# A change to a kernel

A Trainium2 kernel in raw Bass. Each change is traced through the code before it is run; then its result is given, and at the end why.

## The inputs

From the reference program:

~~~python
kernel_name = 'mk_seq_preln_d1_jaxref_r4_71f852'
_drawn_inputs = setup_inputs
def setup_inputs(seed: int=0):
    np.random.seed(seed)
    _w = jnp.asarray
    def _L0_attn_setup():
        import jax, jax.numpy as jnp
        import numpy as np
        D_MODEL = 256
        N_HEADS = 16
        D_K = D_MODEL // N_HEADS
        SEQ = 1024
        BATCH = 2
        LOCAL_WINDOW = 128
        SCALE = 1.0 / float(np.sqrt(D_K))
        INIT = 1.0 / float(np.sqrt(D_MODEL))
        def _local_mask(seq_len: int) -> jnp.ndarray:
            i = jnp.arange(seq_len)[:, None]
            j = jnp.arange(seq_len)[None, :]
            return (j <= i) & (j >= i - LOCAL_WINDOW)
        key = jax.random.key(seed)
        ks = jax.random.split(key, 9)
        mk = lambda k: jax.random.normal(k, (D_MODEL, D_MODEL), dtype=jnp.float32) * INIT
        return {'x': jax.random.normal(ks[0], (BATCH, SEQ, D_MODEL), dtype=jnp.float32), 'Wq': mk(ks[1]), 'bq': jnp.zeros((D_MODEL,), jnp.float32), 'Wk': mk(ks[2]), 'bk': jnp.zeros((D_MODEL,), jnp.float32), 'Wv': mk(ks[3]), 'bv': jnp.zeros((D_MODEL,), jnp.float32), 'Wo': mk(ks[4]), 'bo': jnp.zeros((D_MODEL,), jnp.float32)}
    _L0_attn_in = _L0_attn_setup()
    def _L0_ffn_setup():
        import jax, jax.numpy as jnp
        import numpy as np
        key = jax.random.key(seed)
        kx, kw = jax.random.split(key)
        x = jax.random.normal(kx, (32, 1024, 256), dtype=jnp.float32)
        weight = jax.random.normal(kw, (256, 256), dtype=jnp.float32) * 0.01
        return {'x': x, 'weight': weight}
    _L0_ffn_in = _L0_ffn_setup()
    _d = {'L0_attn_x': _L0_attn_in['x'], 'L0_attn_Wq': _L0_attn_in['Wq'], 'L0_attn_bq': _L0_attn_in['bq'], 'L0_attn_Wk': _L0_attn_in['Wk'], 'L0_attn_bk': _L0_attn_in['bk'], 'L0_attn_Wv': _L0_attn_in['Wv'], 'L0_attn_bv': _L0_attn_in['bv'], 'L0_attn_Wo': _L0_attn_in['Wo'], 'L0_attn_bo': _L0_attn_in['bo'], 'L0_ffn_weight': _L0_ffn_in['weight']}
    _x0 = _d['L0_attn_x']
    _d['L0_attn_x'] = jax.random.normal(jax.random.fold_in(jax.random.key(seed), 1), (8, 1024, 256), dtype=_x0.dtype)
    del _x0
    return _d
def setup_inputs(seed=0):
    import zlib
    import numpy as np
    out = dict(_drawn_inputs(seed))
    spreads = {'L0_attn_bq': (0.0, 0.539),
     'L0_attn_bk': (0.0, 0.8),
     'L0_attn_bv': (0.0, 0.1),
     'L0_attn_bo': (0.0, 0.1)}
    factors = {}
    for name, (base, spread) in spreads.items():
        noise = np.random.default_rng([zlib.crc32(name.encode()), seed]).standard_normal(out[name].shape)
        drawn = base * np.exp(spread * noise) if base else spread * noise
        out[name] = jnp.asarray(drawn.astype(out[name].dtype))
    for name, factor in factors.items():
        out[name] = (out[name] * factor).astype(out[name].dtype)
    return out
~~~

## The kernel

This version passes the check below. Parts that the changes do not touch are left out, as marked.

~~~python
from contextlib import ExitStack
import concourse.bass as bass
from concourse import mybir
F32 = mybir.dt.float32
F32R = mybir.dt.float32r
BF16 = mybir.dt.bfloat16
ACT = mybir.ActivationFunctionType
ALU = mybir.AluOpType
AX = mybir.AxisListType
P = 128
H = 16
DK = 16
D = H * DK
C = D // P
HB = H // C
TILES = 8
PAIRS = TILES // 2
ROWS = TILES * P
QB = 32
WIN = QB + P
SCALE = 0.25
EPS = 1e-5
SPREAD = 1e-9
# ... lines 24 to 28 left out
def build(nc, x, wq_t, wk_t, wv_t, wo_t, wf_t, bq_c, bk_c, bv_c, bo_r, out):
# ... lines 30 to 35 left out
    with ExitStack() as ctx:
# ... lines 37 to 42 left out
        w_hi = {n: sb(f"wh_{n}", [P, C, D], F32R) for n in "qkvo"}
        w_lo = {n: sb(f"wl_{n}", [P, C, D], F32R) for n in "qkvo"}
        w_sign = sb("w_sign", [P, C, D], F32R)
        bq = sb("bq", [P, C])
        bk = sb("bk", [P, C])
# ... lines 48 to 52 left out
        ones = sb("ones", [P, P])
# ... lines 54 to 62 left out
        xt_hi = sb("xt_hi", [P, C, 2 * P], F32R)
        xt_lo = sb("xt_lo", [P, C, 2 * P], F32R)
        q_hi = sb("q_hi", [P, C, 2 * P], F32R)
        q_lo = sb("q_lo", [P, C, 2 * P], F32R)
        q_16 = sb("q_16", [P, C, 2 * P], BF16)
        k_hi = sb("k_hi", [P, C, 2 * P], F32R)
        k_lo = sb("k_lo", [P, C, 2 * P], F32R)
        k_16 = sb("k_16", [P, C, 2 * P], BF16)
# ... lines 71 to 75 left out
        vsum = sb("vsum", [P, D])
# ... lines 77 to 85 left out
        ct_hi = sb("ct_hi", [P, C, P], F32R)
        ct_lo = sb("ct_lo", [P, C, P], F32R)
# ... lines 88 to 98 left out
        t2_hi = sb("t2_hi", [P, C, P], F32R)
        t2_lo = sb("t2_lo", [P, C, P], F32R)
# ... lines 101 to 103 left out
        ga = bank("ga")
        gb = bank("gb")
        gc = bank("gc")
# ... lines 107 to 109 left out
        q_stacked = [sem("q_stacked0"), sem("q_stacked1")]
        k_stacked = [sem("k_stacked0"), sem("k_stacked1")]
# ... lines 112 to 114 left out
        settled = {e: sem(f"settled_{n}") for n, e in (("sp", nc.sync.engine), ("pool", nc.gpsimd.engine), ("dve", nc.vector.engine))}
# ... lines 116 to 123 left out
        t1_filled, xt_hi_done, xt_lo_done = map(sem, ("t1_filled", "xt_hi_done", "xt_lo_done"))
        q_filled, q_hi_done, q_16_done, q_lo_done = map(sem, ("q_filled", "q_hi_done", "q_16_done", "q_lo_done"))
        k_filled, k_hi_done, k_16_done, k_lo_done = map(sem, ("k_filled", "k_hi_done", "k_16_done", "k_lo_done"))
        v_filled, v_done, vsum_step = map(sem, ("v_filled", "v_done", "vsum_step"))
        cb_filled, cb_step, br_filled, brow_done = map(sem, ("cb_filled", "cb_step", "br_filled", "brow_done"))
# ... lines 129 to 134 left out
        pv_filled, u_done = map(sem, ("pv_filled", "u_done"))
        ut_filled, rden_done, cx_done = map(sem, ("ut_filled", "rden_done", "cx_done"))
        ct_filled, ct_hi_done, ct_lo_done = map(sem, ("ct_filled", "ct_hi_done", "ct_lo_done"))
        op_filled, xb_done, x2_done, bn2_done, mv2_done = map(sem, ("op_filled", "xb_done", "x2_done", "bn2_done", "mv2_done"))
        ve2_done, rs2_done, xn2_done = map(sem, ("ve2_done", "rs2_done", "xn2_done"))
        t2_filled, t2_hi_done, t2_lo_done = map(sem, ("t2_filled", "t2_hi_done", "t2_lo_done"))
        ff_filled, y_done = map(sem, ("ff_filled", "y_done"))
        def wait(eng, s, n):
            if not isinstance(n, int) or n > 0:
                eng.wait_ge(s, n)
# ... lines 145 to 147 left out
        def halves(t):
            return t % 2, t // 2
        def parts(b, t):
            def tile(shift):
                bb, tt = b + (t + shift) // TILES, (t + shift) % TILES
# ... lines 153 to 155 left out
            def pair(shift):
# ... lines 157 to 159 left out
                bb, pp = b + n // TILES, n // 2 % PAIRS
# ... lines 161 to 163 left out
            if isinstance(b, int) and b > LAST:
                now = None
            else:
                now = (b, t)
            return now, {"nm": tile(2), "mx": tile(3), "pv": tile(-1), "xr": tile(-2), "op": tile(-3), "ff": tile(-4),
                         "tqv": pair(5), "k": pair(4), "ln": pair(6), "load": pair(7)}
# ... lines 170 to 181 left out
        def _(sp):
            def load_x(b, p):
                i, n = halves(p)
                wait(sp, xn_done, PAIRS * b + p - 1)
                settle(sp, b)
                sp.dma_start(xs[:, i], x_pair[b, p]).then_inc(x_loaded[i], 16)
            def stack(b, p, hi, lo, b16, stack_, max_, shift, order, hi_done, lo_done, b16_done, stacked):
                i, _ = halves(p)
                cols = slice(2 * P * p, 2 * P * (p + 1))
                g = PAIRS * b + p
                wait(sp, sc_filled, SC_FILLS * (TILES * (b - 1) + 2 * p + 2))
                settle(sp, b)
                sp.wait_ge(hi_done, g + 1)
                sp.wait_ge(lo_done, g + 1)
                sp.wait_ge(b16_done, g + 1)
                settle(sp, g)
                for c in range(C):
                    for r, part in enumerate(order):
                        src = (hi, lo)[part]
                        at = 64 * c + DK * r
                        sp.dma_start(stack_[at:at + DK, :, cols].bitcast(F32),
                                     src[:, c, :].bitcast(F32)).then_inc(stacked[i], 16)
                    sp.dma_start(max_[64 * c:64 * c + DK, :, shift + 2 * P * p:shift + 2 * P * (p + 1)],
                                 b16[:, c, :]).then_inc(stacked[i], 16)
            def stack_q(b, p):
                stack(b, p, q_hi, q_lo, q_16, q_stack, q_max, 0, (0, 0, 1), q_hi_done, q_lo_done, q_16_done, q_stacked)
            def stack_k(b, p):
                stack(b, p, k_hi, k_lo, k_16, k_stack, k_max, P, (0, 1, 0), k_hi_done, k_lo_done, k_16_done, k_stacked)
            def stack_nmax(b, t):
                i, _ = halves(t)
                sp.wait_ge(nm_done, TILES * b + t + 1)
                settle(sp, b)
# ... lines 214 to 217 left out
            def load_xr(b, t):
                i, _ = halves(t)
                wait(sp, x2_done, TILES * b + t - 1)
                settle(sp, b)
                sp.dma_start(xr[:, i], x_tile[b, t]).then_inc(xr_loaded[i], 16)
            def slot(b, t):
                now, part = parts(b, t)
# ... lines 225 to 234 left out
                if part["ff"]:
                    bb, tt = part["ff"]
                    i, _ = halves(tt)
                    sp.wait_ge(y_done, TILES * bb + tt + 1)
                    settle(sp, bb)
                    sp.dma_start(y_tile[bb, tt], x2[:, i]).then_inc(y_stored[i], 16)
            load_x(0, 0)
            load_x(0, 1)
            sp.wait_ge(memset_done, 4)
# ... lines 244 to 256 left out
        def _(pool):
# ... lines 258 to 314 left out
            def add_biases(b, t):
# ... lines 316 to 318 left out
                g.tensor_tensor(xr[:, i], xr[:, i], brow[:, :], ALU.add).then_inc(xb_done, 1)
            def rsqrt2(b, t):
# ... lines 321 to 323 left out
                g.tensor_scalar(ve2[:, :], mv2[:, 1:2], EPS, None, ALU.add).then_inc(ve2_done, 1)
                pool.wait_ge(ve2_done, n + 1)
                g.tensor_tensor(rs2[:, :], ve2[:, :], half[:, 0:1], ALU.pow).then_inc(rs2_done, 1)
            def slot(b, t):
                now, part = parts(b, t)
# ... lines 329 to 347 left out
        def _(act):
            a = nc.scalar
            for n, w in zip("qkvof", (wq_t, wk_t, wv_t, wo_t, wf_t)):
                act.dma_start(w_raw[n], w.rearrange("(c p) n -> p c n", p=P)).then_inc(w_loaded[n], 16)
                if n == "q":
                    for dst, src in ((bq, bq_c), (bk, bk_c), (bv, bv_c), (bo, bo_r)):
                        act.dma_start(dst[:, :], src).then_inc(b_loaded, 16)
            for n in "qkvo":
                act.wait_ge(w_loaded[n], 16)
                a.activation(w_hi[n][:, :, :], w_raw[n], ACT.Copy).then_inc(w_hi_done, 1)
            act.wait_ge(b_loaded, 64)
            def xt_part(b, p):
                n = PAIRS * b + p
                act.wait_ge(t1_filled, n + 1)
# ... lines 362 to 368 stand in the diff
                    j = (p - 1) % 2
                    bb, pp = (b, p - 1) if p else (b - 1, PAIRS - 1)
                    act.wait_ge(stacked[j], 128 * (PAIRS // 2 * bb + pp // 2 + 1))
                for c in range(C):
                    last = a.activation(hi[:, c, :], gc[:, 2 * P * c:2 * P * (c + 1)], ACT.Identity, bias=bias[:, c:c + 1])
# ... lines 374 to 379 stand in the diff
                wait(act, pv_filled, TILES * (b - 1) + 2 * p + 2)
                wait(act, vsum_step, TILES * b)
                a.activation(v_ones[:, 2 * p:2 * p + 2, :, 0:DK],
                             gc[:, :].rearrange("p (t h d) -> p t h d", t=2, h=H), ACT.Copy).then_inc(v_done, 1)
            def exp(b, t, f):
                n = TILES * b + t
                q = 2 * P if t < TILES - 1 else P
                act.wait_ge(sc_filled, SC_FILLS * n + f + 1)
                if f == 0:
                    wait(act, pv_filled, n - 1)
                    if isinstance(n, int) and n == 0:
                        act.wait_ge(w_lo_done, 4)
                        act.wait_ge(w_sign_done, 2)
                a.activation(prob[:, t % 2, 2 * f:2 * f + 2, 0:q],
                             sc_bank[f % 2][:, :].rearrange("p (h q) -> p h q", h=2)[:, :, 0:q],
                             ACT.Exp, scale=SCALE).then_inc(exp_done, 1)
            def nmax_part(b, t):
                i, m = halves(t)
                n = TILES * b + t
                act.wait_ge(nm_filled, n + 1)
                wait(act, nmax_stacked[i], 32 * (TILES // 2 * b + m))
                a.activation(nmax_t[:, i, :], gb[0:H, 0:P], ACT.Copy).then_inc(nm_done, 1)
            def slot(b, t):
                now, part = parts(b, t)
                if now:
# ... lines 405 to 414 stand in the diff
                    bb, tt = part["ff"]
                    n = TILES * bb + tt
                    act.wait_ge(t2_filled, n + 1)
                    wait(act, ff_filled, n)
                    a.activation(t2_hi[:, :, :], gb[:, 0:D].rearrange("p (c q) -> p c q", c=C), ACT.Copy).then_inc(t2_hi_done, 1)
# ... lines 420 to 428 stand in the diff
                    bb, tt = part["op"]
                    n = TILES * bb + tt
                    act.wait_ge(ct_filled, n + 1)
                    wait(act, op_filled, n)
                    a.activation(ct_hi[:, :, :], gb[:, 0:D].rearrange("p (c q) -> p c q", c=C), ACT.Copy).then_inc(ct_hi_done, 1)
# ... lines 434 to 458 stand in the diff
            run(act, slot)
        @block.vector
        def _(dve):
            v = nc.vector
            v.memset(q_stack[:, :, :].bitcast(F32), 0.0).then_inc(memset_done, 1)
# ... lines 464 to 467 left out
            v.memset(ones[:, :], 1.0)
            def stats1(b, p):
                i, m = halves(p)
                n = PAIRS * b + p
                dve.wait_ge(x_loaded[i], 16 * (PAIRS // 2 * b + m + 1))
                wait(dve, mv1_done, n)
                for j in range(2):
                    last = v.bn_stats(st1[:, j], xs[:, i, j])
                last.then_inc(bn1_done, 1)
                dve.wait_ge(bn1_done, n + 1)
                wait(dve, xn_done, n)
                settle(dve, n)
                for j in range(2):
                    last = v.bn_aggr(mv1[:, j], st1[:, j])
                last.then_inc(mv1_done, 1)
            def norm1(b, p):
                i, _ = halves(p)
                n = PAIRS * b + p
                dve.wait_ge(rs1_done, n + 1)
                wait(dve, t1_filled, n)
                for j in range(2):
                    last = v.tensor_scalar(xn[:, j], xs[:, i, j], mv1[:, j, 0:1], rs1[:, j:j + 1],
                                           ALU.subtract, ALU.mult)
                last.then_inc(xn_done, 1)
            def norm2(b, t):
                i, _ = halves(t)
                n = TILES * b + t
                dve.wait_ge(rs2_done, n + 1)
                wait(dve, t2_filled, n)
                v.tensor_scalar(xn2[:, :], x2[:, i], mv2[:, 0:1], rs2[:, :],
                                ALU.subtract, ALU.mult).then_inc(xn2_done, 1)
            def xt_part(b, p):
                n = PAIRS * b + p
                dve.wait_ge(xt_hi_done, n + 1)
                v.tensor_tensor(xt_lo[:, :, :], gc[:, :].rearrange("p (c q) -> p c q", c=C),
                                xt_hi[:, :, :].bitcast(F32), ALU.subtract).then_inc(xt_lo_done, 1)
            def qk_part(b, p, hi, lo, bias, hi_done, lo_done):
                dve.wait_ge(hi_done, PAIRS * b + p + 1)
                for c in range(C):
# ... lines 507 to 512 stand in the diff
                dve.wait_ge(mx_filled, n + 1)
                if f == 0:
                    wait(dve, nm_filled, TILES * b + t - 1)
                h0 = HB * rg + heads[0]
                v.tensor_reduce(nmax[:, t % 2, h0:h0 + len(heads)],
                                mx_bank[:, 0:WIN * len(heads)].rearrange("p (h k) -> p h k", k=WIN),
                                AX.X, ALU.max, negate=True).then_inc(mx_done, 1)
            def normalise(b, t):
                n = TILES * b + t
                dve.wait_ge(ut_filled, n + 1)
                ut = ga[:, :].rearrange("p (h e) -> p h e", h=H)
                v.reciprocal(rden[:, :], ut[:, :, DK]).then_inc(rden_done, 1)
                dve.wait_ge(rden_done, n + 1)
                wait(dve, ct_filled, n)
                v.tensor_tensor(cx[:, :, :], ut[:, :, 0:DK], rden[:, :].unsqueeze(2).broadcast_to([P, H, DK]),
                                ALU.mult).then_inc(cx_done, 1)
            def spread_bias(b):
                dve.wait_ge(cb_filled, b + 1)
                wait(dve, xb_done, TILES * b)
                for c in range(C):
                    last = v.tensor_scalar(cb[:, c, :], gc[:, P * c:P * (c + 1)], SPREAD, bvs[:, c:c + 1], ALU.mult, ALU.add)
                last.then_inc(cb_step, 1)
                dve.wait_ge(cb_step, 3 * b + 1)
                wait(dve, br_filled, b)
                v.tensor_copy(cb_hi[:, :, :], cb).then_inc(cb_step, 1)
                dve.wait_ge(cb_step, 3 * b + 2)
                v.tensor_tensor(cb_lo[:, :, :], cb, cb_hi[:, :, :].bitcast(F32), ALU.subtract).then_inc(cb_step, 1)
            def bias_row(b):
                dve.wait_ge(br_filled, b + 1)
                v.tensor_tensor(brow[:, :], gc[:, 0:D], bo[:, :], ALU.add).then_inc(brow_done, 1)
            def slot(b, t):
# ... lines 544 to 555 stand in the diff
                    bb, tt = part["ff"]
                    n = TILES * bb + tt
                    dve.wait_ge(t2_hi_done, n + 1)
                    v.tensor_tensor(t2_lo[:, :, :], gb[:, 0:D].rearrange("p (c q) -> p c q", c=C),
                                    t2_hi[:, :, :].bitcast(F32), ALU.subtract).then_inc(t2_lo_done, 1)
# ... lines 561 to 573 stand in the diff
                    dve.wait_ge(ct_hi_done, n + 1)
                    v.tensor_tensor(ct_lo[:, :, :], gb[:, 0:D].rearrange("p (c q) -> p c q", c=C),
                                    ct_hi[:, :, :].bitcast(F32), ALU.subtract).then_inc(ct_lo_done, 1)
                if part["ff"]:
                    bb, tt = part["ff"]
                    i, _ = halves(tt)
# ... lines 580 to 594 stand in the diff
                    n = TILES * bb + tt
                    dve.wait_ge(op_filled, n + 1)
                    wait(dve, y_stored[i], 16 * (TILES // 2 * bb + m))
                    dve.wait_ge(xb_done, n + 1)
                    v.tensor_tensor(x2[:, i], ga[:, 0:D], xr[:, i], ALU.add).then_inc(x2_done, 1)
                    dve.wait_ge(x2_done, n + 1)
                    wait(dve, mv2_done, n)
                    v.bn_stats(st2[:, :], x2[:, i]).then_inc(bn2_done, 1)
                    dve.wait_ge(bn2_done, n + 1)
# ... lines 604 to 609 stand in the diff
                                ALU.subtract).then_inc(w_lo_done, 1)
            stats1(0, 0)
            split_w(0, "q")
            norm1(0, 0)
            for i, n in enumerate("kvo"):
                split_w(i + 1, n)
            dve.wait_ge(b_loaded, 64)
            v.scalar_tensor_tensor(bvs[:, :], bv[:, :], ROWS * SPREAD, bv[:, :], ALU.mult, ALU.add).then_inc(bvs_done, 1)
# ... lines 618 to 626 stand in the diff
            v.tensor_scalar(w_neg, w_raw["f"], 0.0, None, ALU.is_lt).then_inc(w_sign_done, 1)
# ... lines 628 to 639 stand in the diff
                row_max(0, 2, f)
            dve.wait_ge(bvs_done, 1)
            run(dve, slot)
        @block.tensor
        def _(pe):
            mm = nc.tensor.matmul
            def products(dst, terms):
                terms = [(l(c), r(c)) for l, r in terms for c in range(C)]
                for j, (l, r) in enumerate(terms):
                    last = mm(dst, l, r, start=j == 0, stop=j == len(terms) - 1)
                return last
            def t1(b, p):
                n = PAIRS * b + p
                pe.wait_ge(xn_done, n + 1)
                if p == 0:
                    wait(pe, brow_done, b)
                else:
                    wait(pe, k_lo_done, n)
                for c in range(C):
                    for j in range(2):
# ... lines 660 to 688 stand in the diff
                if f == 0 and t % 2 == 0:
                    i, m = halves(t // 2)
                    pe.wait_ge(q_stacked[i], 128 * (PAIRS // 2 * b + m + 1))
                    pe.wait_ge(k_stacked[i], 128 * (PAIRS // 2 * b + m + 1))
                wait(pe, mx_done, n)
                dst = mx_bank[:, 0:WIN * len(heads)].rearrange("p (h k) -> p h k", k=WIN)
                hs = slice(0, len(heads))
                if t == 0:
                    mm(dst, ident16[:, :], window0[:, hs, :], start=True, stop=False, skip_group_check=True)
                else:
                    mm(dst[:, :, 0:QB], ident16[:, :], window[:, hs, 0:QB], start=True, stop=False, skip_group_check=True)
                    mm(dst[:, :, P:WIN], ident16[:, :], window[:, hs, P:WIN], start=False, stop=False, skip_group_check=True)
                for j, h in enumerate(heads):
                    for blk in range(P // QB):
                        at = P * t + QB * blk
                        last = mm(mx_bank[QB * blk:QB * (blk + 1), WIN * j:WIN * (j + 1)],
                                  q_max[64 * rg:64 * rg + DK, h, at:at + QB],
                                  k_max[64 * rg:64 * rg + DK, h, at:at + WIN],
                                  start=False, stop=j == len(heads) - 1, skip_group_check=True)
                last.then_inc(mx_filled, 1)
            def turn_max(b, t):
                n = TILES * b + t
                pe.wait_ge(mx_done, MXF * (n + 1))
                wait(pe, ct_lo_done, n - 5)
                wait(pe, nm_done, n)
                nc.tensor.transpose(gb[0:H, 0:P], nmax[:, t % 2, :], ident[:, :]).then_inc(nm_filled, 1)
            def scores(b, t, f):
                n = TILES * b + t
                if f == 0:
                    for tt in ((0, 1) if t == 0 else (t + 1,) if t < TILES - 1 else ()):
                        i, m = halves(tt)
                        pe.wait_ge(nmax_stacked[i], 32 * (TILES // 2 * b + m + 1))
                wait(pe, exp_done, SC_FILLS * n + f - 1)
                q = 2 * P if t < TILES - 1 else P
                for j in range(2):
                    rg, h = divmod(2 * f + j, HB)
                    last = mm(sc_bank[f % 2][:, 2 * P * j:2 * P * j + q],
                              k_stack[64 * rg:64 * rg + SUMS, h, P * t:P * (t + 1)],
                              q_stack[64 * rg:64 * rg + SUMS, h, P * t:P * t + q], start=True, stop=True)
                last.then_inc(sc_filled, 1)
            def prob_v(b, t, f):
                n = TILES * b + t
                cg, nxt = divmod(f, 2)
                if nxt and t == TILES - 1:
# ... lines 733 to 738 stand in the diff
                for j in range(4):
                    h = 4 * cg + j
                    last = mm(pv_bank[(t + nxt) % 2][32 * j:32 * (j + 1), P * cg:P * (cg + 1)],
                              v_ones[:, t, h, :], prob[:, t % 2, h, P * nxt:P * (nxt + 1)],
                              start=cg == 0 and (nxt == 1 or t == 0), stop=cg == 3 and not nxt, skip_group_check=True)
                if f == (7 if t < TILES - 1 else 6):
                    last.then_inc(pv_filled, 1)
            def turn_u(b, t):
                n = TILES * b + t
                pe.wait_ge(u_done, n + 1)
                wait(pe, x2_done, n)
                for cg in range(4):
                    last = nc.tensor.transpose(ga[:, P * cg:P * (cg + 1)], u[:, t % 2, P * cg:P * (cg + 1)], ident[:, :])
                last.then_inc(ut_filled, 1)
            def turn_c(b, t):
                n = TILES * b + t
                pe.wait_ge(cx_done, n + 1)
                wait(pe, t2_lo_done, n)
                if isinstance(n, int) and n == 0:
                    pe.wait_ge(nm_done, 6)
                flat = cx[:, :, :].rearrange("p h d -> p (h d)")
                for c in range(C):
                    last = nc.tensor.transpose(gb[:, P * c:P * (c + 1)], flat[:, P * c:P * (c + 1)], ident[:, :])
                last.then_inc(ct_filled, 1)
            def o_proj(dst, hi, lo):
                return products(dst, [(lambda c: hi[:, c, :], lambda c: w_hi["o"][:, c, :]),
                                      (lambda c: hi[:, c, :], lambda c: w_lo["o"][:, c, :]),
                                      (lambda c: lo[:, c, :], lambda c: w_hi["o"][:, c, :])])
            def turn_x2(b, t, later):
                n = TILES * b + t
                pe.wait_ge(xn2_done, n + 1)
                if later:
                    pe.wait_ge(nm_done, n + 7)
                else:
                    pe.wait_ge(ct_lo_done, n + 1)
# ... lines 774 to 882 stand in the diff
            for f in range(MXF):
                max_scores(0, 2, f)
            pe.wait_ge(w_sign_done, 2)
            run(pe, slot)
def kernel(L0_attn_x, L0_attn_Wq, L0_attn_bq, L0_attn_Wk, L0_attn_bk, L0_attn_Wv, L0_attn_bv, L0_attn_Wo,
# ... lines 888 to 891 left out
    def by_place(w):
        w = np.asarray(w)
        return w.reshape(C, HB, DK, -1).transpose(0, 2, 1, 3).reshape(D, -1)
# ... lines 895 to 915 left out
~~~

## The check

Each version is built for the chip and then run in the instruction-level simulator with its race detector on. The run must end, and the outputs must be finite and agree with the reference within bounds. A version can fail by a data race, a semaphore race, a deadlock, NaN or inf, wrong values, a read of memory that it has not written, or a refusal by the build. The simulator fills memory that was never written with NaN and refuses most reads of bytes that still belong to an earlier tile. The race detector takes semaphore waits and drains, with what follows from them, as order. Queue order serves between TensorE's matmuls and transposes, except in the row-tile case below; on another engine it does not order a compute instruction's write after an earlier compute instruction's read, whatever the distance. It also counts as data races, when nothing orders them, two engines on one PSUM bank and 32-partition quadrant, reads included; two matmuls from different row tiles of one tiling mode into one bank and quadrant; and two Pool instructions in which different Q7 cores both read or both write the same 16 partitions, the cores being counted from each operand's start partition. A wait on an engine's compute instruction covers its earlier compute instructions. Most reads of SBUF or PSUM bytes last written under another tensor's name are refused, padding included.

## Change 1, to the kernel above

~~~diff
--- before.py
+++ after.py
@@ -362,7 +362,6 @@
                 wait(act, k_filled, n)
                 a.activation(xt_hi[:, :, :], gc[:, :].rearrange("p (c q) -> p c q", c=C), ACT.Copy).then_inc(xt_hi_done, 1)
             def qk_part(b, p, filled, hi, b16, bias, hi_done, b16_done, stacked):
-                i, _ = halves(p)
                 n = PAIRS * b + p
                 act.wait_ge(filled, n + 1)
                 if not isinstance(n, int) or n > 0:
@@ -374,6 +373,10 @@
                 last.then_inc(hi_done, 1)
                 act.wait_ge(hi_done, n + 1)
                 a.activation(b16[:, :, :], hi[:, :, :].bitcast(F32), ACT.Copy).then_inc(b16_done, 1)
+            def q_part(b, p):
+                qk_part(b, p, q_filled, q_hi, q_16, bq, q_hi_done, q_16_done, q_stacked)
+            def k_part(b, p):
+                qk_part(b, p, k_filled, k_hi, k_16, bk, k_hi_done, k_16_done, k_stacked)
             def v_part(b, p):
                 n = PAIRS * b + p
                 act.wait_ge(v_filled, n + 1)
@@ -405,10 +408,10 @@
                     exp(b, t, 0)
                 if part["nm"]:
                     nmax_part(*part["nm"])
-                if now:
-                    exp(b, t, 1)
                 if part["tqv"]:
                     xt_part(*part["tqv"])
+                if now:
+                    exp(b, t, 1)
                 if now:
                     exp(b, t, 2)
                 if part["ff"]:
@@ -420,9 +423,9 @@
                 if now:
                     exp(b, t, 3)
                 if part["tqv"]:
-                    qk_part(*part["tqv"], q_filled, q_hi, q_16, bq, q_hi_done, q_16_done, q_stacked)
+                    q_part(*part["tqv"])
                 if part["k"]:
-                    qk_part(*part["k"], k_filled, k_hi, k_16, bk, k_hi_done, k_16_done, k_stacked)
+                    k_part(*part["k"])
                 if now:
                     exp(b, t, 4)
                 if part["op"]:
@@ -434,25 +437,24 @@
                 if now:
                     exp(b, t, 5)
                     exp(b, t, 6)
+                    exp(b, t, 7)
                 if part["pv"]:
                     bb, tt = part["pv"]
                     n = TILES * bb + tt
                     act.wait_ge(pv_filled, n + 1)
                     wait(act, ut_filled, n - 1)
                     a.activation(u[:, tt % 2, :], pv_bank[tt % 2][:, :], ACT.Copy).then_inc(u_done, 1)
-                if now:
-                    exp(b, t, 7)
                 if part["tqv"]:
                     v_part(*part["tqv"])
             def project(b, p):
                 xt_part(b, p)
-                qk_part(b, p, q_filled, q_hi, q_16, bq, q_hi_done, q_16_done, q_stacked)
+                q_part(b, p)
                 v_part(b, p)
             act.wait_ge(memset_done, 5)
             project(0, 0)
-            qk_part(0, 0, k_filled, k_hi, k_16, bk, k_hi_done, k_16_done, k_stacked)
+            k_part(0, 0)
             project(0, 1)
-            qk_part(0, 1, k_filled, k_hi, k_16, bk, k_hi_done, k_16_done, k_stacked)
+            k_part(0, 1)
             nmax_part(0, 0)
             project(0, 2)
             nmax_part(0, 1)
@@ -507,6 +509,10 @@
                     last = v.scalar_tensor_tensor(lo[:, c, :], gc[:, 2 * P * c:2 * P * (c + 1)], bias[:, c:c + 1],
                                                   hi[:, c, :].bitcast(F32), ALU.add, ALU.subtract)
                 last.then_inc(lo_done, 1)
+            def q_part(b, p):
+                qk_part(b, p, q_hi, q_lo, bq, q_hi_done, q_lo_done)
+            def k_part(b, p):
+                qk_part(b, p, k_hi, k_lo, bk, k_hi_done, k_lo_done)
             def row_max(b, t, f):
                 rg, heads = MX_FILLS[f]
                 n = MXF * (TILES * b + t) + f
@@ -544,12 +550,12 @@
                 now, part = parts(b, t)
                 if part["op"]:
                     normalise(*part["op"])
+                if part["tqv"]:
+                    xt_part(*part["tqv"])
+                if part["mx"]:
+                    row_max(*part["mx"], 0)
                 if part["ff"]:
                     norm2(*part["ff"])
-                if part["mx"]:
-                    row_max(*part["mx"], 0)
-                if part["tqv"]:
-                    xt_part(*part["tqv"])
                 if part["mx"]:
                     row_max(*part["mx"], 1)
                 if part["ff"]:
@@ -561,13 +567,11 @@
                 if part["mx"]:
                     row_max(*part["mx"], 2)
                 if part["tqv"]:
-                    qk_part(*part["tqv"], q_hi, q_lo, bq, q_hi_done, q_lo_done)
+                    q_part(*part["tqv"])
                 if part["k"]:
-                    qk_part(*part["k"], k_hi, k_lo, bk, k_hi_done, k_lo_done)
+                    k_part(*part["k"])
                 if part["mx"]:
                     row_max(*part["mx"], 3)
-                if part["ln"]:
-                    stats1(*part["ln"])
                 if part["op"]:
                     bb, tt = part["op"]
                     n = TILES * bb + tt
@@ -580,15 +584,15 @@
                     dve.wait_ge(ff_filled, TILES * bb + tt + 1)
                     v.tensor_tensor(x2[:, i], ga[:, 0:D], x2[:, i], ALU.add).then_inc(y_done, 1)
                 if part["ln"]:
-                    norm1(*part["ln"])
+                    stats1(*part["ln"])
                 if part["mx"]:
                     row_max(*part["mx"], 4)
+                if part["ln"]:
+                    norm1(*part["ln"])
                 if now and t == 2:
                     spread_bias(b)
                 if part["mx"]:
                     row_max(*part["mx"], 5)
-                if now and t == 2:
-                    bias_row(b)
                 if part["op"]:
                     bb, tt = part["op"]
                     i, m = halves(tt)
@@ -604,6 +608,8 @@
                     wait(dve, xn2_done, n)
                     settle(dve, n)
                     v.bn_aggr(mv2[:, :], st2[:, :]).then_inc(mv2_done, 1)
+                if now and t == 2:
+                    bias_row(b)
             def split_w(i, n):
                 dve.wait_ge(w_hi_done, i + 1)
                 v.tensor_tensor(w_lo[n][:, :, :], w_raw[n], w_hi[n][:, :, :].bitcast(F32),
@@ -618,9 +624,9 @@
             stats1(0, 1)
             norm1(0, 1)
             xt_part(0, 0)
-            qk_part(0, 0, q_hi, q_lo, bq, q_hi_done, q_lo_done)
+            q_part(0, 0)
             stats1(0, 2)
-            qk_part(0, 0, k_hi, k_lo, bk, k_hi_done, k_lo_done)
+            k_part(0, 0)
             norm1(0, 2)
             dve.wait_ge(w_loaded["f"], 16)
             v.tensor_scalar(w_pos, w_raw["f"], 0.0, None, ALU.is_gt)
@@ -628,12 +634,12 @@
             dve.wait_ge(w_sign_done, 1)
             v.tensor_tensor(w_sign[:, :, :], w_pos, w_neg, ALU.subtract).then_inc(w_sign_done, 1)
             xt_part(0, 1)
-            qk_part(0, 1, q_hi, q_lo, bq, q_hi_done, q_lo_done)
-            qk_part(0, 1, k_hi, k_lo, bk, k_hi_done, k_lo_done)
+            q_part(0, 1)
+            k_part(0, 1)
             for f in range(MXF):
                 row_max(0, 0, f)
             xt_part(0, 2)
-            qk_part(0, 2, q_hi, q_lo, bq, q_hi_done, q_lo_done)
+            q_part(0, 2)
             for f in range(MXF):
                 row_max(0, 1, f)
             for f in range(MXF):
@@ -660,29 +666,32 @@
                         last = nc.tensor.transpose(gc[:, 2 * P * c + P * j:2 * P * c + P * (j + 1)],
                                                    xn[:, j, P * c:P * (c + 1)], ident[:, :])
                 last.then_inc(t1_filled, 1)
-            def qk(b, p, w, filled):
-                for m in range(C):
-                    cols = slice(P * m, P * (m + 1))
-                    last = products(gc[:, 2 * P * m:2 * P * (m + 1)],
-                                    [(lambda c: w_hi[w][:, c, cols], lambda c: xt_hi[:, c, :]),
-                                     (lambda c: w_hi[w][:, c, cols], lambda c: xt_lo[:, c, :]),
-                                     (lambda c: w_lo[w][:, c, cols], lambda c: xt_hi[:, c, :])])
-                last.then_inc(filled, 1)
-            def q_proj(b, p):
-                pe.wait_ge(xt_lo_done, PAIRS * b + p + 1)
-                qk(b, p, "q", q_filled)
-            def v_proj(b, p):
-                pe.wait_ge(q_lo_done, PAIRS * b + p + 1)
-                for j in range(2):
-                    rows = slice(P * j, P * (j + 1))
-                    last = products(gc[:, D * j:D * (j + 1)],
-                                    [(lambda c: xt_hi[:, c, rows], lambda c: w_hi["v"][:, c, :]),
-                                     (lambda c: xt_hi[:, c, rows], lambda c: w_lo["v"][:, c, :]),
-                                     (lambda c: xt_lo[:, c, rows], lambda c: w_hi["v"][:, c, :])])
-                last.then_inc(v_filled, 1)
-            def k_proj(b, p):
-                pe.wait_ge(v_done, PAIRS * b + p + 1)
-                qk(b, p, "k", k_filled)
+            def qk(m, w, filled):
+                cols = slice(P * m, P * (m + 1))
+                last = products(gc[:, 2 * P * m:2 * P * (m + 1)],
+                                [(lambda c: w_hi[w][:, c, cols], lambda c: xt_hi[:, c, :]),
+                                 (lambda c: w_hi[w][:, c, cols], lambda c: xt_lo[:, c, :]),
+                                 (lambda c: w_lo[w][:, c, cols], lambda c: xt_hi[:, c, :])])
+                if m == C - 1:
+                    last.then_inc(filled, 1)
+            def q_proj(b, p, m):
+                if m == 0:
+                    pe.wait_ge(xt_lo_done, PAIRS * b + p + 1)
+                qk(m, "q", q_filled)
+            def v_proj(b, p, j):
+                if j == 0:
+                    pe.wait_ge(q_lo_done, PAIRS * b + p + 1)
+                rows = slice(P * j, P * (j + 1))
+                last = products(gc[:, D * j:D * (j + 1)],
+                                [(lambda c: xt_hi[:, c, rows], lambda c: w_hi["v"][:, c, :]),
+                                 (lambda c: xt_hi[:, c, rows], lambda c: w_lo["v"][:, c, :]),
+                                 (lambda c: xt_lo[:, c, rows], lambda c: w_hi["v"][:, c, :])])
+                if j == 1:
+                    last.then_inc(v_filled, 1)
+            def k_proj(b, p, m):
+                if m == 0:
+                    pe.wait_ge(v_done, PAIRS * b + p + 1)
+                qk(m, "k", k_filled)
             def max_scores(b, t, f):
                 rg, heads = MX_FILLS[f]
                 n = MXF * (TILES * b + t) + f
@@ -733,6 +742,9 @@
                     return
                 if f == 0:
                     pe.wait_ge(prob_masked, 2 * n + 1)
+                    if t == 0:
+                        wait(pe, u_done, n - 1)
+                if f == 1:
                     wait(pe, u_done, n)
                 if f == 4:
                     pe.wait_ge(prob_masked, 2 * n + 2)
@@ -774,109 +786,123 @@
                 for c in range(C):
                     last = nc.tensor.transpose(gb[:, P * c:P * (c + 1)], xn2[:, P * c:P * (c + 1)], ident[:, :])
                 last.then_inc(t2_filled, 1)
+            def second_layer(b, t, later):
+                n = TILES * b + t
+                pe.wait_ge(t2_lo_done, n + 1)
+                if later:
+                    pe.wait_ge(cx_done, n + 2)
+                else:
+                    pe.wait_ge(x2_done, n + 1)
+                products(ga[:, 0:D], [(lambda c: t2_hi[:, c, :], lambda c: w_sign[:, c, :]),
+                                      (lambda c: t2_lo[:, c, :], lambda c: w_sign[:, c, :])]).then_inc(ff_filled, 1)
+            def sum_bias(b):
+                pe.wait_ge(vsum_step, TILES * (b + 1))
+                pe.wait_ge(k_lo_done, PAIRS * (b + 1))
+                for c in range(C):
+                    last = mm(gc[:, P * c:P * (c + 1)], vsum[:, P * c:P * (c + 1)], ones[:, :], start=True, stop=True)
+                last.then_inc(cb_filled, 1)
+            def out_proj(b, t):
+                n = TILES * b + t
+                pe.wait_ge(ct_lo_done, n + 1)
+                wait(pe, y_done, n)
+                o_proj(ga[:, 0:D], ct_hi, ct_lo).then_inc(op_filled, 1)
             def slot(b, t):
                 now, part = parts(b, t)
+                op, ff, tqv, k, mx, pv = (part[n] for n in ("op", "ff", "tqv", "k", "mx", "pv"))
                 if now:
                     scores(b, t, 0)
-                if part["pv"]:
-                    prob_v(*part["pv"], 0)
-                if part["op"]:
-                    turn_u(*part["op"])
                 if part["nm"]:
                     turn_max(*part["nm"])
-                if part["mx"]:
-                    max_scores(*part["mx"], 0)
+                if tqv:
+                    t1(*tqv)
+                if op:
+                    turn_u(*op)
+                if mx:
+                    max_scores(*mx, 0)
+                if pv:
+                    prob_v(*pv, 0)
                 if now:
                     scores(b, t, 1)
-                if part["pv"]:
-                    prob_v(*part["pv"], 1)
-                if part["tqv"]:
-                    t1(*part["tqv"])
-                if part["mx"]:
-                    max_scores(*part["mx"], 1)
+                if k:
+                    k_proj(*k, 0)
+                if mx:
+                    max_scores(*mx, 1)
+                if pv:
+                    prob_v(*pv, 1)
                 if now:
                     scores(b, t, 2)
-                if part["pv"]:
-                    prob_v(*part["pv"], 2)
-                if part["ff"]:
-                    turn_x2(*part["ff"], part["nm"])
-                if part["mx"]:
-                    max_scores(*part["mx"], 2)
+                if ff:
+                    turn_x2(*ff, part["nm"])
+                if tqv:
+                    q_proj(*tqv, 0)
+                if mx:
+                    max_scores(*mx, 2)
+                if pv:
+                    prob_v(*pv, 2)
                 if now:
                     scores(b, t, 3)
-                if part["pv"]:
-                    prob_v(*part["pv"], 3)
-                if part["tqv"]:
-                    q_proj(*part["tqv"])
-                if part["k"]:
-                    k_proj(*part["k"])
-                if part["mx"]:
-                    max_scores(*part["mx"], 3)
+                if tqv:
+                    q_proj(*tqv, 1)
+                if k:
+                    k_proj(*k, 1)
+                if mx:
+                    max_scores(*mx, 3)
+                if pv:
+                    prob_v(*pv, 3)
                 if now:
                     scores(b, t, 4)
-                if part["pv"]:
-                    prob_v(*part["pv"], 4)
-                if part["op"]:
-                    turn_c(*part["op"])
+                if op:
+                    turn_c(*op)
+                if ff:
+                    second_layer(*ff, op)
+                if pv:
+                    prob_v(*pv, 4)
                 if now:
                     scores(b, t, 5)
-                if part["pv"]:
-                    prob_v(*part["pv"], 5)
-                if part["ff"]:
-                    bb, tt = part["ff"]
-                    n = TILES * bb + tt
-                    pe.wait_ge(t2_lo_done, n + 1)
-                    if part["op"]:
-                        pe.wait_ge(cx_done, n + 2)
-                    else:
-                        pe.wait_ge(x2_done, n + 1)
-                    products(ga[:, 0:D], [(lambda c: t2_hi[:, c, :], lambda c: w_sign[:, c, :]),
-                                          (lambda c: t2_lo[:, c, :], lambda c: w_sign[:, c, :])]).then_inc(ff_filled, 1)
-                if part["mx"]:
-                    max_scores(*part["mx"], 4)
+                if tqv:
+                    v_proj(*tqv, 0)
+                if now and t == 2:
+                    sum_bias(b)
+                if mx:
+                    max_scores(*mx, 4)
+                if pv:
+                    prob_v(*pv, 5)
                 if now:
                     scores(b, t, 6)
-                if part["pv"]:
-                    prob_v(*part["pv"], 6)
-                if now and t == 2:
-                    pe.wait_ge(vsum_step, TILES * (b + 1))
-                    pe.wait_ge(k_lo_done, PAIRS * (b + 1))
-                    for c in range(C):
-                        last = mm(gc[:, P * c:P * (c + 1)], vsum[:, P * c:P * (c + 1)], ones[:, :], start=True, stop=True)
-                    last.then_inc(cb_filled, 1)
-                if part["mx"]:
-                    max_scores(*part["mx"], 5)
+                if mx:
+                    max_scores(*mx, 5)
+                if op:
+                    out_proj(*op)
+                if pv:
+                    prob_v(*pv, 6)
                 if now:
                     scores(b, t, 7)
-                if part["pv"]:
-                    prob_v(*part["pv"], 7)
+                if tqv:
+                    v_proj(*tqv, 1)
                 if now and t == 2:
                     pe.wait_ge(cb_step, 3 * (b + 1))
                     o_proj(gc[:, 0:D], cb_hi, cb_lo).then_inc(br_filled, 1)
-                if part["op"]:
-                    bb, tt = part["op"]
-                    n = TILES * bb + tt
-                    pe.wait_ge(ct_lo_done, n + 1)
-                    wait(pe, y_done, n)
-                    o_proj(ga[:, 0:D], ct_hi, ct_lo).then_inc(op_filled, 1)
-                if part["tqv"]:
-                    v_proj(*part["tqv"])
+                if pv:
+                    prob_v(*pv, 7)
+            def both(proj, b, p):
+                for m in range(2):
+                    proj(b, p, m)
             pe.wait_ge(consts_done, 1)
             t1(0, 0)
             pe.wait_ge(w_lo_done, 4)
-            q_proj(0, 0)
-            v_proj(0, 0)
-            k_proj(0, 0)
+            both(q_proj, 0, 0)
+            both(v_proj, 0, 0)
+            both(k_proj, 0, 0)
             t1(0, 1)
-            q_proj(0, 1)
-            v_proj(0, 1)
-            k_proj(0, 1)
+            both(q_proj, 0, 1)
+            both(v_proj, 0, 1)
+            both(k_proj, 0, 1)
             for f in range(MXF):
                 max_scores(0, 0, f)
             turn_max(0, 0)
             t1(0, 2)
-            q_proj(0, 2)
-            v_proj(0, 2)
+            both(q_proj, 0, 2)
+            both(v_proj, 0, 2)
             for f in range(MXF):
                 max_scores(0, 1, f)
             turn_max(0, 1)
~~~

### Trace

1. Hunks, in diff order.
- ACT `qk_part`: drops `i`. New `q_part`/`k_part` wrappers exist on ACT and on DVE.
- ACT `slot`: `xt_part` moves before `exp(b, t, 1)`; `exp(b, t, 7)` moves before the `u` copy (pv_bank, `u_done`).
- DVE `slot`: `xt_part` moves before `row_max` 0, `norm2` after it; `stats1` after y, `norm1` after `row_max` 4; `bias_row` to the slot's end.
- PE: `qk` and `v_proj` are split into halves of bank gc.
- `prob_v`: the `u_done` wait is split between f 0 and f 1.
- PE `slot`: a new order. `second_layer`, `sum_bias` and `out_proj` become functions; the prologue uses `both`.

2. Names. After `i` goes, the body of `qk_part` uses only `n`, `j`, `bb`, `pp`, `c`, `last`. The wrappers pass the same arguments as the old calls. In PE `slot` the generator's `n` is local to it. All names resolve.

3. Halves in gc. `products(gc[:, 2 * P * m:2 * P * (m + 1)]` starts with `start=j == 0`. By the Trainium skill's PSUM page this clears bits over the whole 2 KiB bank and leaves data alone. Could m=1 damage m=0? Half 0 has had all six products by then, so its data stays. Damage would need another group open in gc between the halves. `pair(5)` and `pair(4)` have opposite parity, so tqv runs in odd slots and k in even ones. Between q0 and q1 come mx2, pv2 and sc3; between k0 and k1, mx1, pv1, sc2, `turn_x2` and others; between v0 and v1, mx4, pv5, sc6, mx5, `out_proj`, pv6 and sc7. None is in gc. Only the second half increments `filled`, so ACT and DVE never read gc early.

4. Ownership of gc. In odd slot n: `t1` waits `k_lo_done`, ACT `xt_part` reads, DVE `xt_part` subtracts, q0 waits `xt_lo_done`, v0 waits `q_lo_done`, and k0 in slot n+1 waits `v_done`. `k_lo_done` implies ACT's `hi_done`, so both readers are covered. At t=2: k carries pair 3, k1 is before `sum_bias`, which waits `k_lo_done` at 4(b+1). `br_filled` waits `cb_step` at 3(b+1), after DVE read gc. At t=3, `t1` has p=0 of batch b+1 and waits `brow_done` at b+1. The bank always has one owner.

5. The weaker `u_done` wait. Tile n writes bank t%2 for even f and (t+1)%2 for odd f. Bank (t+1)%2 holds tile n-1, and f=1 waits `u_done` at n, which covers it. At f=0 with t>0 bank t%2 was opened by tile n-1's f=1, which waited until tile n-2 was copied. At f=0 with t=0, `start` is true on bank 0, last held by tile n-2 (t=6); `wait(pe, u_done, n - 1)` covers it. Tile t=7 returns at f=1 and starts no bank. Then t=0, f=1 takes bank 1 and waits for tile 7 by `u_done` at n. While ACT copies the other bank, f=0 writes a different bank, so no collision arises. For n=0, -1 is skipped by `wait`.

6. Banks ga and gb. ga in slot n: `turn_u` (op n-3, waits `x2_done` n-3), `second_layer` (ff n-4, `cx_done` n-2), `out_proj` (`y_done` n-3), then next slot's `turn_u` (`x2_done` n-2). Each wait names the previous reader. gb: `turn_max` waits `ct_lo_done` n-3; `turn_x2` waits `nm_done` n+3; `turn_c` waits `t2_lo_done` n-3. The relative orders are kept. Without ff, slot 3 has `turn_c` wait `nm_done` 6, which slot 3's tile 5 supplies.

7. Can PE and ACT block each other? ACT order: exp0, nmax, xt, exp1, exp2, t2_hi, exp3, q or k, exp4, ct_hi, exp5, exp6, exp7, u, v. PE order: sc0, turn_max, t1, turn_u, mx0, pv0, sc1, k0, mx1, pv1, sc2, turn_x2, q0, mx2, pv2, sc3, q1/k1, mx3, pv3, sc4, turn_c, ff, pv4, sc5, v0, sum, mx4, pv5, sc6, mx5, out, pv6, sc7, v1, br, pv7. `scores` f needs exp f-2. ACT xt precedes exp1 and its `t1` precedes sc1. q_part follows exp3 and q1 precedes sc4, which needs only exp2. The `u` copy needs pv7, last in PE's slot, and exp7 comes before it; PE waits on `u_done` for that copy no earlier than pv1 of slot n+1, and on exp7 at sc1 there. No cycle between these two.

8. PE against DVE. DVE: normalise, xt, max0, norm2, max1, t2_lo, max2, q/k, max3, ct_lo, y, stats1, max4, norm1, spread, max5, x2/bn2/mv2, bias_row. xt needs t1 and ACT only. mx1 needs max0; `turn_x2` needs norm2, which needs only max0 before it. mx3 needs max2, which needs t2_lo from `turn_x2` after sc2. v0 needs q_lo, from q1. mx4 needs max3. y needs `second_layer`, before pv4. `out_proj` needs y, and mx5 before it needs max4, behind y anyway. norm1 and spread hold only max5, which nothing in PE's slot n waits for; br waits `cb_step`, and spread needs `sum_bias`, issued earlier. mv2 waits `xn2_done`, set by norm2 above. bias_row needs br, and x2 before it needs out, which precedes br.

9. Pool. Its slot lines are left out. Does the earlier `sum_bias` (before sc6, not after) hit `vsum_step` too soon? Values of pair 3 are complete in slot 1. A Pool sum standing behind work that needs exp6 would be the danger; the two `prob_masked` counts per tile suggest steps by half tile, and needing exp7 would also have blocked the older order, where sc7 followed the sum. stats1 moved behind ct_lo and y, but those need PE only up to `second_layer`, before pv4, so they require `prob_masked` 2(n-1)+1, as the older position did through mx3. norm1 waits `rs1_done` behind max4, which needs less of the slot than before. bias_row now follows x2, whose `xb_done` 8b was already awaited in spread. Nothing printed closes a loop through Pool, though its order is unseen.

10. Writes after earlier reads, DVE's own or another engine's, which queue order does not settle here. st1: `mv1_done`. mv1: `xn_done`. xn: `t1_filled`. xn2: `t2_filled`. x2: `y_stored`, behind y and so behind norm2 and bn_stats. rden: `ut_filled` of the next tile follows `turn_c`, which waited `cx_done`. brow: spread waited `xb_done`. xt_lo: `xt_hi_done` carries ACT's `k_filled`, after which PE no longer reads it. q_lo: `hi_done` carries the `stacked` wait. v_ones, which ACT writes: `pv_filled` for tile n-2, in slot n-1. Moving blocks removed none of these waits.

11. SP waits on the stack sources, `nm_done`, `x2_done` and `y_done`; each is set in the same slot as before. mx0 in an odd slot needs the k pair of slot n-1, whose DMAs depend on k_part there and on scores of a tile four slots old. The last slots have op without now, and `second_layer` with op absent falls to `x2_done` n+1, the old branch.

12. Weighing: no fault is found in the printed lines. The riskiest new access is `prob_v` f=0 without the full `u_done` wait, closed by the parity of `pv_bank[(t + nxt) % 2]` and the wait at f=1. What remains is the unseen Pool order around the earlier `sum_bias`, which could only show as a hang. The forecast is a pass.

Verdict before the run: it passes the check (chance of passing: 86 in 100).

### Result

The version passed the check.

## Why change 1 passed

A near version failed with a data race:

~~~text
PsumBankConflict: PSUM bank conflict (core 0): DVE READ(gc) and the earlier Activation READ(gc) both use PSUM bank 7, partitions 0-31, and nothing orders them: the earlier instruction is Activation instruction #16 and engine DVE is only synchronized with Activation instructions through #15.
Prior Instruction I-1394 : ACT Activation out=[dt.float32r@q_hi_set+256:[[512, 128], [1, 256]]] in=[dt.float32@gc_set+256:[[512, 128], [1, 256]], dt.float32@bq_set+1:[[2, 128], [1, 1]], 1, 0] func=ActivationFunctionType.Identity  update:S[q_hi_done]++1
[cut]
~~~

From that version to this one (the hunks that bear on the fault; 10 others are left out):

~~~diff
--- before.py
+++ after.py
@@ -360,23 +360,22 @@
                 n = PAIRS * b + p
                 act.wait_ge(t1_filled, n + 1)
-                wait(act, k_filled, C * n)
+                wait(act, k_filled, n)
                 a.activation(xt_hi[:, :, :], gc[:, :].rearrange("p (c q) -> p c q", c=C), ACT.Copy).then_inc(xt_hi_done, 1)
-            def qk_part(b, p, c, filled, hi, b16, bias, hi_done, b16_done, stacked):
+            def qk_part(b, p, filled, hi, b16, bias, hi_done, b16_done, stacked):
                 n = PAIRS * b + p
-                if c == 0:
-                    act.wait_ge(filled, C * (n + 1))
-                if c == 0 and (not isinstance(n, int) or n > 0):
+                act.wait_ge(filled, n + 1)
+                if not isinstance(n, int) or n > 0:
                     j = (p - 1) % 2
                     bb, pp = (b, p - 1) if p else (b - 1, PAIRS - 1)
                     act.wait_ge(stacked[j], 128 * (PAIRS // 2 * bb + pp // 2 + 1))
-                a.activation(hi[:, c, :], gc[:, 2 * P * c:2 * P * (c + 1)], ACT.Identity,
-                             bias=bias[:, c:c + 1]).then_inc(hi_done, 1)
-                if c == C - 1:
-                    act.wait_ge(hi_done, C * (n + 1))
-                    a.activation(b16[:, :, :], hi[:, :, :].bitcast(F32), ACT.Copy).then_inc(b16_done, 1)
-            def q_part(b, p, c):
-                qk_part(b, p, c, q_filled, q_hi, q_16, bq, q_hi_done, q_16_done, q_stacked)
-            def k_part(b, p, c):
-                qk_part(b, p, c, k_filled, k_hi, k_16, bk, k_hi_done, k_16_done, k_stacked)
+                for c in range(C):
+                    last = a.activation(hi[:, c, :], gc[:, 2 * P * c:2 * P * (c + 1)], ACT.Identity, bias=bias[:, c:c + 1])
+                last.then_inc(hi_done, 1)
+                act.wait_ge(hi_done, n + 1)
+                a.activation(b16[:, :, :], hi[:, :, :].bitcast(F32), ACT.Copy).then_inc(b16_done, 1)
+            def q_part(b, p):
+                qk_part(b, p, q_filled, q_hi, q_16, bq, q_hi_done, q_16_done, q_stacked)
+            def k_part(b, p):
+                qk_part(b, p, k_filled, k_hi, k_16, bk, k_hi_done, k_16_done, k_stacked)
             def v_part(b, p):
                 n = PAIRS * b + p
@@ -510,12 +504,14 @@
                 v.tensor_tensor(xt_lo[:, :, :], gc[:, :].rearrange("p (c q) -> p c q", c=C),
                                 xt_hi[:, :, :].bitcast(F32), ALU.subtract).then_inc(xt_lo_done, 1)
-            def qk_part(b, p, c, hi, lo, bias, hi_done, lo_done):
-                dve.wait_ge(hi_done, C * (PAIRS * b + p) + c + 1)
-                v.scalar_tensor_tensor(lo[:, c, :], gc[:, 2 * P * c:2 * P * (c + 1)], bias[:, c:c + 1],
-                                       hi[:, c, :].bitcast(F32), ALU.add, ALU.subtract).then_inc(lo_done, 1)
-            def q_part(b, p, c):
-                qk_part(b, p, c, q_hi, q_lo, bq, q_hi_done, q_lo_done)
-            def k_part(b, p, c):
-                qk_part(b, p, c, k_hi, k_lo, bk, k_hi_done, k_lo_done)
+            def qk_part(b, p, hi, lo, bias, hi_done, lo_done):
+                dve.wait_ge(hi_done, PAIRS * b + p + 1)
+                for c in range(C):
+                    last = v.scalar_tensor_tensor(lo[:, c, :], gc[:, 2 * P * c:2 * P * (c + 1)], bias[:, c:c + 1],
+                                                  hi[:, c, :].bitcast(F32), ALU.add, ALU.subtract)
+                last.then_inc(lo_done, 1)
+            def q_part(b, p):
+                qk_part(b, p, q_hi, q_lo, bq, q_hi_done, q_lo_done)
+            def k_part(b, p):
+                qk_part(b, p, k_hi, k_lo, bk, k_hi_done, k_lo_done)
             def row_max(b, t, f):
                 rg, heads = MX_FILLS[f]
~~~

The riskiest place is the PSUM bank `gc`, which ACT and DVE both read in `qk_part`. The rule, given by the task's check and the Trainium skill's PSUM page, is that two engines must not be on one bank and quadrant together, reads and disjoint columns included.

The change splits only PE's filling: `if m == C - 1:` keeps `filled` until both halves exist. ACT then reads both halves and issues `last.then_inc(hi_done, 1)` once. DVE's `dve.wait_ge(hi_done, PAIRS * b + p + 1)` therefore stands behind both ACT reads.

The near version incremented `hi_done` for each half, and DVE waited for `C * (PAIRS * b + p) + c + 1`. With c=0 that admits DVE after ACT's first half, while ACT's second may still be reading. The message shows this: the unordered ACT instruction #16 writes `q_hi_set+256`, the c=1 half, and DVE is synchronized only through #15. The DVE instruction is not printed; it is likely the c=0 `scalar_tensor_tensor` into `q_lo`. ACT already waited for both fills at c=0, so PE plays no part.

The other moves keep their waits as far as printed; for `pv_bank`, the `u_done` wait at f=1 and the one at t=0 suffice.

On a chip. No chip run of this version is shown, and a pass in the simulator leaves that open.

The trace in hindsight. Steps 3 to 5 decided the forecast: half fills, ownership of `gc`, and the split `u_done` wait. Steps 3 and 4 cover PE against the readers but never test ACT's read against DVE's read, the near version's fault.
Step 8, "norm2, which needs only max0 before it": it also waits `rs2_done` from Pool and `t2_filled`. Step 8, "norm1 and spread hold only max5": they also stand before x2, bn2, mv2 and `bias_row`. Step 9, "which needs less of the slot than before": at t=2 `max_scores` 4 now stands behind `sum_bias` and its waits on `vsum_step` and `k_lo_done`, where the older order put it before them, so max4 and norm1 need more there. None of these makes a cycle in the printed lines.
Step 3's parity of `pair(5)` and `pair(4)`, and step 9's Pool order, rest on left-out lines. The result settles the doubt of a hang through Pool at the earlier `sum_bias`, in the simulator only.

To carry over. When a PSUM bank's fill or drain is split into halves, check that each reader's semaphore covers every access of the other engine to that bank and quadrant, not only the half that the reader uses; two engines' reads of disjoint columns there still collide when nothing orders them.
